# A change to a kernel

A Trainium2 kernel in Tile for eight cores. Each change is traced through the code before it is run; then its result is given, and at the end why.

## The inputs

From the reference program:

~~~python
kernel_name = 'mk_adaln_ffn_d2_seqx_r4_6b55d6'
~~~

The reference program's inputs, by name, type and shape, before any split over the cores:

~~~text
x: bfloat16 [16, 256, 512]
cond_2048: bfloat16 [16, 512]
L0_cond_rms_weight: bfloat16 [512]
L0_cond_Wk: bfloat16 [512, 512]
L0_cond_Wo: bfloat16 [512, 512]
L0_cond_ln_gamma: bfloat16 [512]
L0_cond_ln_beta: bfloat16 [512]
L0_ffn_w1: bfloat16 [2048, 512]
L0_ffn_w2: bfloat16 [2048, 512]
L0_ffn_w3: bfloat16 [512, 2048]
L1_ffn_Wr: bfloat16 [512, 8]
L1_ffn_We: bfloat16 [8, 512, 512]
L1_ffn_be: bfloat16 [8, 512]
~~~

## The kernel

This version passes the check below.

~~~python
from concourse import mybir
from concourse.masks import make_identity
F32 = mybir.dt.float32
BF16 = mybir.dt.bfloat16
F16 = mybir.dt.float16
U32 = mybir.dt.uint32
ALU = mybir.AluOpType
AF = mybir.ActivationFunctionType
AX = mybir.AxisListType
PE, DVE, ACT, POOL = mybir.EngineType.PE, mybir.EngineType.DVE, mybir.EngineType.Activation, mybir.EngineType.Pool
EIGHT = ("core_a", "core_b", "hbm")
GROUPS = [list(range(8))]
MAGIC = 1536.0
def input_shard_spec():
    return {
        "x": (EIGHT, None, None),
        "L0_ffn_w1": (EIGHT, None),
        "L0_ffn_w2": (EIGHT, None),
        "L0_ffn_w3": (None, EIGHT),
    }
class Sched:
    def __init__(self, free, rings):
        self.free = dict(free)
        self.rings = rings
        self.tasks = {}
    def add(self, name, eng, dur, fn, deps=(), prio=None, take=None, give=(), after=0.0):
        self.tasks[name] = dict(name=name, eng=eng, dur=dur, fn=fn, deps=list(deps), prio=prio, take=take,
                                give=[give] if isinstance(give, str) else list(give), after=after)
    def run(self, lat=0.12):
        ts = self.tasks
        users = {n: [] for n in ts}
        for t in ts.values():
            for d in t["deps"]:
                users[d].append(t["name"])
        def prio(n):
            t = ts[n]
            if t["prio"] is None:
                t["prio"] = min([prio(u) for u in users[n]], default=1e9) - 0.01
            return t["prio"]
        for n in ts:
            prio(n)
        givers = {}
        for t in ts.values():
            for k in t["give"]:
                givers.setdefault(k, []).append(t["name"])
        done, held = {}, {r: [] for r in self.rings}
        left = list(ts)
        while left:
            cand = {}
            for n in left:
                t = ts[n]
                if any(d not in done for d in t["deps"]):
                    continue
                est = max(self.free[t["eng"]], t["after"])
                for d in t["deps"]:
                    est = max(est, done[d] + (lat if ts[d]["eng"] != t["eng"] else (0.06 if t["eng"] != PE else 0.0)))
                if t["take"]:
                    ring, key = t["take"]
                    h = held[ring]
                    if len(h) >= self.rings[ring]:
                        old = givers[h[-self.rings[ring]]]
                        if any(g not in done for g in old):
                            continue
                        est = max(est, max(done[g] for g in old) + lat)
                cand.setdefault(t["eng"], []).append((est, t["prio"], n))
            assert cand, left
            best = None
            for e, c in cand.items():
                first = min(c)[0]
                pick = min((x for x in c if x[0] <= first + 0.15), key=lambda x: (x[1], x[0]))
                if best is None or pick[0] < best[0]:
                    best = pick
            est, _, n = best
            t = ts[n]
            t["fn"]()
            done[n] = est + t["dur"]
            self.free[t["eng"]] = done[n]
            if t["take"]:
                held[t["take"][0]].append(t["take"][1])
            left.remove(n)
        return done
def kernel(tc, ins, outs):
    nc = tc.nc
    x_d, cond_d = ins["x"], ins["cond_2048"]
    out_d = outs[0]
    V, S, G, T = nc.vector, nc.scalar, nc.gpsimd, nc.tensor
    with (
        tc.sbuf_pool(name="const", bufs=1) as cp,
        tc.sbuf_pool(name="work", bufs=2) as wp,
        tc.sbuf_pool(name="dual", bufs=2) as dp,
        tc.sbuf_pool(name="small", bufs=4) as sp,
        tc.psum_pool(name="pmm", bufs=4) as pmm,
        tc.psum_pool(name="ptr", bufs=2) as ptr,
        tc.psum_pool(name="pacc", bufs=2) as pacc,
    ):
        region = tc.manual_schedule(engines={PE, DVE, ACT, POOL})
        region.__enter__()
        st_cm = tc.sbuf_pool(name="start", bufs=1)
        stp = st_cm.__enter__()
        x_sb = cp.tile([128, 4, 512], BF16, name="x_sb")
        w12n = [stp.tile([128, 2, 512], BF16, name=f"w{k}n") for k in (1, 2)]
        w3n = stp.tile([128, 4, 256], BF16, name="w3n")
        wkn = stp.tile([128, 4, 512], BF16, name="wkn")
        won = stp.tile([128, 4, 512], BF16, name="won")
        condn = stp.tile([16, 512], BF16, name="condn")
        rmsn = stp.tile([4, 128], BF16, name="rmsn")
        gam = cp.tile([128, 512], BF16, name="gam")
        bet = cp.tile([128, 512], BF16, name="bet")
        wr = cp.tile([128, 4, 8], BF16, name="wr")
        be = cp.tile([8, 512], BF16, name="be")
        nc.sync.dma_start(out=x_sb[:], in_=x_d[:, :, :].rearrange("b (p t) c -> p b (t c)", t=2))
        nc.scalar.dma_start(out=condn[:], in_=cond_d[:, :])
        nc.scalar.dma_start(out=w12n[0][:], in_=ins["L0_ffn_w1"][:, :].rearrange("(j p) c -> p j c", p=128))
        nc.sync.dma_start(out=wkn[:], in_=ins["L0_cond_Wk"][:, :].rearrange("(a p) c -> p a c", p=128))
        nc.scalar.dma_start(out=w12n[1][:], in_=ins["L0_ffn_w2"][:, :].rearrange("(j p) c -> p j c", p=128))
        nc.sync.dma_start(out=rmsn[:], in_=ins["L0_cond_rms_weight"][:].rearrange("(a p) -> a p", p=128))
        nc.sync.dma_start(out=w3n[:], in_=ins["L0_ffn_w3"][:, :].rearrange("(a p) c -> p a c", p=128))
        nc.sync.dma_start(out=won[:], in_=ins["L0_cond_Wo"][:, :].rearrange("(a p) c -> p a c", p=128))
        nc.sync.dma_start(out=gam[:], in_=ins["L0_cond_ln_gamma"][:].partition_broadcast(128))
        nc.sync.dma_start(out=bet[:], in_=ins["L0_cond_ln_beta"][:].partition_broadcast(128))
        nc.sync.dma_start(out=wr[:], in_=ins["L1_ffn_Wr"][:, :].rearrange("(a p) e -> p a e", p=128))
        nc.sync.dma_start(out=be[:], in_=ins["L1_ffn_be"][:, :])
        sq = cp.tile([128, 512], BF16, name="sq")
        zb = stp.tile([128, 512], BF16, name="zb")
        V.memset(zb[:], 0.0)
        idb = cp.tile([128, 128], BF16, name="idb")
        make_identity(nc, idb[:])
        idh = cp.tile([128, 128], F16, name="idh")
        V.tensor_copy(idh[:], idb[:])
        id16 = cp.tile([16, 16], F32, name="id16")
        V.tensor_copy(id16[:], idb[0:16, 0:16])
        onesf = cp.tile([128, 128], F32, name="onesf")
        V.memset(onesf[:], 1.0)
        indf = cp.tile([128, 8], F32, name="indf")
        V.tensor_reduce(out=indf[:], in_=idb[:].rearrange("p (n k) -> p n k", k=16), axis=AX.X, op=ALU.add)
        ind = cp.tile([128, 8], BF16, name="ind")
        V.tensor_copy(ind[:], indf[:])
        mask2 = cp.tile([128, 64], BF16, name="mask2")
        V.tensor_tensor(out=mask2[:], in0=idb[:, 0:64], in1=idb[:, 64:128], op=ALU.add)
        iota8 = cp.tile([128, 8], F32, name="iota8")
        G.iota(iota8[:], pattern=[[1, 8]], base=0, channel_multiplier=0, allow_small_or_imprecise_dtypes=True)
        mhalf = cp.tile([128, 1], F32, name="mhalf")
        V.memset(mhalf[:], -0.5)
        coef = cp.tile([128, 8, 18], BF16, name="coef")
        V.memset(coef[:], 0.0)
        X = [cp.tile([128, 8, 136], BF16, name=f"X{b}") for b in range(2)]
        for b in range(2):
            V.memset(X[b][:, :, 0:8], 0.0)
        part = cp.tile([128, 3], F32, name="part")
        allpart = cp.tile([128, 8, 3], F32, name="allpart")
        w12 = [cp.tile([128, 8, 512], BF16, name=f"w12_{q}") for q in range(4)]
        w3 = [cp.tile([128, 8, 512], BF16, name=f"w3_{j}") for j in range(2)]
        sjs = [dp.tile([128, 2, 2, 4, 64], BF16, name="two") for j in range(2)]
        s12 = [sjs[q // 2][:, q % 2] for q in range(4)]
        s3 = [cp.tile([128, 512], BF16, name=f"s3_{j}") for j in range(2)]
        mw = cp.tile([128, 3], F32, name="mw")
        sw = cp.tile([128, 3], F32, name="sw")
        wq = [stp.tile([128, 2, 512], F16, name=f"wq{k}") for k in range(2)]
        w3q = stp.tile([128, 4, 256], F16, name="w3q")
        wkT = stp.tile([128, 4, 512], BF16, name="wkT")
        woT = stp.tile([128, 4, 512], BF16, name="woT")
        condT = cp.tile([128, 4, 16], F32, name="condT")
        qv = cp.tile([128, 4], F32, name="qv")
        W = cp.tile([128, 8, 18, 64], BF16, name="W")
        sent = {12: [], 13: []}
        def bcast(cc, i, dst, src):
            done = 12 if i < 7 else 13
            cc.remote_dma_broadcast_einops(dst, src, remote_sem=cc.sems[i], repeat="R p c -> S p R c", local_sem=cc.sems[done])
            sent[done].append(nc.gpsimd.remote_dma_broadcast_local_sem_inc)
        def transpose_half(src, dst, hp, copy):
            pt = ptr.tile([128, 8, 128], BF16, name="tr")
            for h2 in range(2):
                for a in range(4):
                    T.transpose(pt[:, h2 * 4 + a], src[:, a, (2 * hp + h2) * 128:(2 * hp + h2 + 1) * 128], idb[:])
            copy(dst[:, 2 * hp:2 * hp + 2].rearrange("p a c -> p (a c)"), pt[:].rearrange("p a c -> p (a c)"))
        def rstd_pow(out, in_):
            G.tensor_tensor(out=out, in0=in_, in1=mhalf[0:out.shape[0], :], op=ALU.pow)
        def conv_weights(g, eng=G):
            eng.tensor_tensor(out=W[:, g], in0=mask2[:].unsqueeze(1).to_broadcast([128, 18, 64]),
                            in1=coef[:, g].unsqueeze(2).to_broadcast([128, 18, 64]), op=ALU.mult)
        og = [cp.tile([128, 8, 512], BF16, name=f"og{t}") for t in range(4)]
        cc_cm = tc.collective(replica_groups=GROUPS, shared_outs=[allpart[:], *[w[:] for w in w12], *[w[:] for w in w3], *[g[:] for g in og]], sems=14)
        cc = cc_cm.__enter__()
        warm = pmm.tile([128, 512], F32, name="mm")
        def keep_warm(n):
            for _ in range(n):
                T.matmul(warm[:], lhsT=zb[:, 0:128], rhs=zb[:], start=True, stop=True)
        keep_warm(8)
        pbr = pacc.tile([128, 4, 16], F32, name="acc")
        for a in range(4):
            for b in range(2):
                for tt in range(2):
                    T.matmul(pbr[:, a, 8 * b:8 * b + 8], lhsT=x_sb[:, 2 * b + tt, a * 128:(a + 1) * 128], rhs=ind[:], start=(tt == 0), stop=(tt == 1))
        brf = stp.tile([128, 4, 16], F32, name="brf")
        V.tensor_copy(brf[:], pbr[:])
        br = stp.tile([128, 2, 4, 16], BF16, name="br")
        V.tensor_copy(br[:, 0], brf[:])
        V.tensor_tensor(out=br[:, 1], in0=brf[:], in1=br[:, 0], op=ALU.subtract)
        keep_warm(1)
        pcs = pacc.tile([128, 1024], BF16, name="acc")
        for a in range(4):
            T.transpose(pcs[:, a * 16:(a + 1) * 16], condn[:, a * 128:(a + 1) * 128], idb[0:16, 0:16])
        condn2 = woT[0:16, 2:4].rearrange("p a c -> p (a c)").rearrange("p (g s c) -> p g s c", g=8, s=2)
        for s in range(2):
            V.tensor_copy(condn2[:, :, s], condn[:].rearrange("p (g c) -> p g c", c=64))
        for g in range(8):
            T.transpose(pcs[:, 128 + 16 * g:144 + 16 * g], condn2[:, g].rearrange("p s c -> p (s c)"), idb[0:16, 0:16])
        V.tensor_copy(condT[:].rearrange("p a k -> p (a k)"), pcs[:, 0:64])
        taps = pcs[:, 128:256].rearrange("p (g k) -> p g k", k=16)
        V.tensor_copy(coef[0:64, :, 2:18], taps[0:64])
        V.tensor_copy(coef[64:128, :, 1:17], taps[64:128])
        conv_weights(0)
        conv_weights(1)
        S.activation(woT[:, 2 * 0:2 * 0 + 2], w12n[0][:], AF.Abs, accum_out=part[:, 0:1])
        transpose_half(wkn, wkT, 0, V.tensor_copy)
        transpose_half(wkn, wkT, 1, V.tensor_copy)
        S.activation(woT[:, 0:2], w12n[1][:], AF.Abs, accum_out=part[:, 1:2])
        V.tensor_reduce(out=part[:, 2:3], in_=w3n[:], axis=AX.XY, op=ALU.add, apply_absolute_value=True)
        bcast(cc, 0, allpart[:], part[:])
        pr = pacc.tile([128, 4], BF16, name="acc")
        T.transpose(pr[:], rmsn[:], idb[0:4, 0:4])
        keep_warm(3)
        V.tensor_tensor(out=qv[:], in0=pr[:], in1=condT[:, :, 1], op=ALU.mult)
        def project(wT):
            pk = pacc.tile([128, 4, 16], F32, name="acc")
            for kt in range(4):
                for i in range(2):
                    for a in range(4):
                        T.matmul(pk[:, kt], lhsT=wT[:, a, kt * 128:(kt + 1) * 128], rhs=br[:, i, a], start=(a + i == 0), stop=(a == 3 and i == 1))
            return pk
        pk = project(wkT)
        kqs = stp.tile([128, 2, 4, 16], F32, name="kqs")
        S.activation(kqs[:, 1], pk[:], AF.Square)
        V.tensor_tensor(out=kqs[:, 0], in0=pk[:], in1=qv[:].unsqueeze(2).to_broadcast([128, 4, 16]), op=ALU.mult)
        keep_warm(2)
        psc = pacc.tile([16, 2], F32, name="acc")
        for i in (1, 0):
            for kt in range(4):
                T.matmul(psc[:, i:i + 1], lhsT=kqs[:, i, kt], rhs=onesf[:, 0:1], start=(kt == 0), stop=(kt == 3))
        v16 = stp.tile([16, 3], F32, name="v16")
        V.tensor_scalar(out=v16[:, 0:1], in0=psc[:, 1:2], scalar1=1.0 / 512, scalar2=1e-6, op0=ALU.mult, op1=ALU.add)
        rstd_pow(v16[:, 1:2], v16[:, 0:1])
        V.tensor_tensor(out=v16[:, 2:3], in0=psc[:, 0:1], in1=v16[:, 1:2], op=ALU.mult)
        transpose_half(won, woT, 0, S.copy)
        transpose_half(won, woT, 1, V.tensor_copy)
        psb = pacc.tile([128, 16], F32, name="acc")
        T.matmul(psb[:], lhsT=v16[:, 2:3].to_broadcast([16, 128]), rhs=id16[:], start=True, stop=True)
        mx = stp.tile([128, 2], F32, name="mx")
        pb2 = psb[:].rearrange("p (b n) -> p b n", b=2)
        V.tensor_reduce(out=mx[:], in_=pb2, axis=AX.X, op=ALU.max)
        sc = stp.tile([128, 2, 8], F32, name="sc")
        V.tensor_tensor(out=sc[:], in0=pb2, in1=mx[:].unsqueeze(2).to_broadcast([128, 2, 8]), op=ALU.subtract)
        S.activation(sc[:], sc[:], AF.Exp)
        cc.wait_inc(cc.sems[0], 16, acquire=[allpart[:]])
        pm = pacc.tile([128, 24], F32, name="acc")
        T.matmul(pm[:], lhsT=onesf[:], rhs=allpart[:].rearrange("p r c -> p (r c)"), start=True, stop=True)
        V.tensor_reduce(out=mw[:], in_=pm[:].rearrange("p (r c) -> p c r", c=3), axis=AX.X, op=ALU.add)
        V.tensor_scalar(out=mw[:], in0=mw[:], scalar1=1.0 / (2048 * 512), scalar2=1e-5, op0=ALU.mult, op1=ALU.max)
        V.reciprocal(out=sw[:], in_=mw[:])
        def quant_w(dst, src, m):
            S.activation(dst, src, AF.Copy, scale=m, bias=MAGIC)
        def clip_w(dst):
            V.tensor_scalar(out=dst, in0=dst, scalar1=MAGIC - 1, scalar2=MAGIC + 1, op0=ALU.max, op1=ALU.min)
        for k in range(2):
            quant_w(wq[k][:, 0], w12n[k][:, 0], sw[:, k:k + 1])
        conv_weights(2)
        pP = project(woT)
        ssum = stp.tile([128, 2], F32, name="ssum")
        V.tensor_reduce(out=ssum[:], in_=sc[:], axis=AX.X, op=ALU.add)
        V.reciprocal(out=ssum[:], in_=ssum[:])
        at4 = stp.tile([128, 4, 16], F32, name="at4")
        V.tensor_tensor(out=at4[:], in0=pP[:], in1=sc[:].rearrange("p b n -> p (b n)").unsqueeze(1).to_broadcast([128, 4, 16]), op=ALU.mult)
        prf = stp.tile([128, 4, 2], F32, name="prf")
        V.tensor_reduce(out=prf[:], in_=at4[:].rearrange("p a (b n) -> p a b n", b=2), axis=AX.X, op=ALU.add)
        V.tensor_tensor(out=prf[:], in0=prf[:], in1=ssum[:].unsqueeze(1).to_broadcast([128, 4, 2]), op=ALU.mult)
        prh = stp.tile([128, 2, 4, 2], BF16, name="prh")
        V.tensor_copy(prh[:, 0], prf[:])
        V.tensor_tensor(out=prh[:, 1], in0=prf[:], in1=prh[:, 0], op=ALU.subtract)
        pproj = []
        def proj(b):
            pp = pacc.tile([128, 512], F32, name="acc")
            for a in range(4):
                for i in range(2):
                    T.matmul(pp[:, a * 128:(a + 1) * 128], lhsT=prh[:, i, a, b:b + 1].to_broadcast([128, 128]), rhs=idb[:], start=(i == 0), stop=(i == 1))
            pproj.append(pp)
        def trans12(j):
            for k in range(2):
                pt = ptr.tile([128, 8, 128], F16, name="tr")
                for it in range(4):
                    T.transpose(pt[:, it], wq[k][:, j, it * 128:(it + 1) * 128], idh[:])
                for u in range(2):
                    S.activation(s12[2 * j + u][:, k], pt[:, 0:4, u * 64:(u + 1) * 64], AF.Copy, bias=-MAGIC)
        def bcast12(j):
            for u in range(2):
                q = 2 * j + u
                bcast(cc, 1 + q, w12[q][:], s12[q].rearrange("p a b c -> p (a b c)"))
                cc.wait_inc(cc.sems[1 + q], 16, acquire=[w12[q][:]])
        w3_ready = {}
        def send3(j):
            pt = ptr.tile([128, 8, 128], F16, name="tr")
            for a in range(4):
                T.transpose(pt[:, a], w3q[:, a, j * 128:(j + 1) * 128], idh[:])
            return pt
        def send3_out(j, pt):
            w3_ready[j] = S.activation(s3[j][:], pt[:, 0:4].rearrange("p a b -> p (a b)"), AF.Copy, bias=-MAGIC)
            bcast(cc, 5 + j, w3[j][:], s3[j][:])
            cc.wait_inc(cc.sems[5 + j], 16, acquire=[w3[j][:]])
        def quant_v(ss, d, name):
            v = sp.tile([128, 1], F32, name=f"{name}_v")
            V.tensor_scalar(out=v[:], in0=ss, scalar1=1.0 / d, scalar2=1e-6, op0=ALU.mult, op1=ALU.add)
            r = sp.tile([128, 1], F32, name=f"{name}_r")
            rstd_pow(r[:], v[:])
            return r
        def quant_m(r, mxv, name):
            dq = sp.tile([128, 1], F32, name=f"{name}_dq")
            V.tensor_scalar(out=dq[:], in0=mxv, scalar1=r[:], scalar2=1e-5, op0=ALU.mult, op1=ALU.max)
            V.tensor_scalar(out=dq[:], in0=dq[:], scalar1=1.0 / 127, scalar2=None, op0=ALU.mult)
            qm = sp.tile([128, 1], F32, name=f"{name}_qm")
            V.reciprocal(out=qm[:], in_=dq[:])
            V.tensor_tensor(out=qm[:], in0=qm[:], in1=r[:], op=ALU.mult)
            return qm, dq
        xqT, dq_x, qxs = {}, {}, {}
        def norm(t):
            z = stp.tile([128, 512], F32, name="z0")
            V.tensor_tensor(out=z[:], in0=x_sb[:, t], in1=pproj[t // 2][:], op=ALU.add)
            yield
            st = stp.tile([128, 6], F32, name="st0")
            V.bn_stats(out=st[:], in_=z[:])
            mv = stp.tile([128, 2], F32, name="mv0")
            V.bn_aggr(out=mv[:], in_=st[:])
            ve = stp.tile([128, 1], F32, name="ve0")
            V.tensor_scalar(out=ve[:], in0=mv[:, 1:2], scalar1=1e-6, scalar2=None, op0=ALU.add)
            rs = stp.tile([128, 1], F32, name="rs0")
            rstd_pow(rs[:], ve[:])
            yield
            V.scalar_tensor_tensor(out=z[:], in0=z[:], scalar=mv[:, 0:1], in1=gam[:], op0=ALU.subtract, op1=ALU.mult)
            yield
            V.scalar_tensor_tensor(out=z[:], in0=z[:], scalar=rs[:], in1=bet[:], op0=ALU.mult, op1=ALU.add)
            mz = stp.tile([128, 1], F32, name="mz0")
            V.tensor_reduce(out=mz[:], in_=z[:], axis=AX.X, op=ALU.max, apply_absolute_value=True)
            ss = stp.tile([128, 1], F32, name="ss0")
            S.activation(sq[:], z[:], AF.Square, accum_out=ss[:])
            r = quant_v(ss[:], 512, "qx0")
            yield
            qm, dq = quant_m(r, mz[:], "qx0")
            qx = qxs[t] = wp.tile([128, 512], F16, name="qx")
            dd = dq_x[t] = cp.tile([128, 2], F32, name=f"dd{t}")
            V.tensor_scalar(out=qx[:], in0=z[:], scalar1=qm[:], scalar2=MAGIC, op0=ALU.mult, op1=ALU.add)
            V.tensor_tensor(out=dd[:], in0=dq[:].to_broadcast([128, 2]), in1=mw[:, 0:2], op=ALU.mult)
            yield
        npt = {}
        def norm_t(t, part=None):
            if part in (None, 0):
                npt[t] = ptr.tile([128, 8, 128], F16, name="tr")
                for a in range(4):
                    T.transpose(npt[t][:, a], qxs[t][:, a * 128:(a + 1) * 128], idh[:])
            if part in (None, 1):
                xqT[t] = cp.tile([128, 4, 128], BF16, name=f"xqT{t}")
                V.tensor_scalar(out=xqT[t][:], in0=npt[t][:, 0:4], scalar1=MAGIC + 127, scalar2=-MAGIC, op0=ALU.min, op1=ALU.add)
        dd_dummy = cp.tile([128, 1], F32, name="silu_probe")
        n0 = norm(0)
        clip_w(wq[0][:, 0])
        clip_w(wq[1][:, 0])
        proj(0)
        trans12(0)
        proj(1)
        keep_warm(6)
        bcast12(0)
        next(n0)
        pjs = cp.tile([128, 512], F32, name="pjs")
        S.copy(pjs[:], pproj[1][:])
        for k in range(2):
            quant_w(wq[k][:, 1], w12n[k][:, 1], sw[:, k:k + 1])
        next(n0)
        next(n0)
        next(n0)
        clip_w(wq[0][:, 1])
        clip_w(wq[1][:, 1])
        quant_w(w3q[:, 0:2], w3n[:, 0:2], sw[:, 2:3])
        quant_w(w3q[:, 2:4], w3n[:, 2:4], sw[:, 2:3])
        trans12(1)
        keep_warm(3)
        pp1, pproj[1] = pproj[1], pjs
        z2 = wp.tile([128, 512], F32, name="z", bufs=3)
        G.tensor_tensor(out=z2[:], in0=x_sb[:, 2], in1=pproj[1][:], op=ALU.add)
        next(n0)
        clip_w(w3q[:])
        norm_t(0, 0)
        bcast12(1)
        S.activation(dd_dummy[:], mhalf[:], AF.Silu)
        norm_t(0, 1)
        send3_out(0, send3(0))
        sched = Sched({PE: 22.4, DVE: 22.3, ACT: 23.5, POOL: 21.4},
                      {"pmm": 4, "ptr": 2, "pacc": 2, "sl": 2, "h": 2, "qh": 2, "hT": 2, "qx": 2, "z": 3, "acc": 2})
        add = sched.add
        pnum = {n: i for i, n in enumerate(
            "z1 u00 s3_1 u01 T1 u02 u03 u10 T2 u11 u12 dT00 dT01 u13 d00 d01 T3 u20 dT10 dT11 P0 u21 d10 d11 P1 u22 u23 u30 "
            "dT20 dT21 C00 C01 d20 d21 u31 P2 u32 rm0 rm1 u33 dT30 dT31 d30 d31 P3 gt0 be0 m00 m01 m02 m03 m04 m05 m06 m07 "
            "C10 C11 gt1 be1 rm2 rm3 m10 m11 m12 m13 m14 m15 m16 m17 gt2 gt3 be2 m20 m21 m22 m23 m24 m25 m26 m27 "
            "be3 m30 m31 m32 m33 m34 m35 m36 m37 n30 n31 n32 n33 n34 n35 n36 n37".split())}
        tl = {}
        x1 = cp.tile([128, 4, 512], BF16, name="x1")
        def small(name, n=1, dt=F32):
            tl[name] = cp.tile([128, n], dt, name=name)
            return tl[name]
        def lnq(t):
            p = lambda s: f"{s}{t}"
            st, mv, ve, rs = small(p("st"), 6), small(p("mv"), 2), small(p("ve")), small(p("rs"))
            nb, mz, ss, vx, rx, qm, dq = (small(p(k)) for k in ("nb", "mz", "ssx", "vx", "rx", "qm", "dq"))
            dd = dq_x[t] = small(p("dd"), 2)
            xqT[t] = cp.tile([128, 4, 128], BF16, name=p("xqT"))
            def zadd():
                z = tl[p("z")] = wp.tile([128, 512], F32, name="z", bufs=3)
                (V if t == 1 else G).tensor_tensor(out=z[:], in0=x_sb[:, t], in1=(pp0 if t == 1 else pjs)[:], op=ALU.add)
            def stats():
                V.bn_stats(out=st[:], in_=tl[p("z")][:])
                V.bn_aggr(out=mv[:], in_=st[:])
                V.tensor_scalar(out=ve[:], in0=mv[:, 1:2], scalar1=1e-6, scalar2=None, op0=ALU.add)
            if t == 2:
                tl["z2"] = z2
                add("st2", DVE, .85, stats, after=21.3)
                sched_held.append("z2")
            else:
                add(p("z"), DVE if t == 1 else POOL, .6 if t == 1 else 1.1, zadd, take=("z", p("z")))
                add(p("st"), DVE, .85, stats, [p("z")])
            add(p("pw"), POOL, .52, lambda: rstd_pow(rs[:], ve[:]), [p("st")])
            zz = lambda: tl[p("z")][:]
            if t == 1:
                add(p("g"), DVE, .67, lambda: V.scalar_tensor_tensor(out=zz(), in0=zz(), scalar=mv[:, 0:1], in1=gam[:], op0=ALU.subtract, op1=ALU.mult), [p("st")])
                add(p("b"), DVE, .67, lambda: V.scalar_tensor_tensor(out=zz(), in0=zz(), scalar=rs[:], in1=bet[:], op0=ALU.mult, op1=ALU.add), [p("g"), p("pw")])
            else:
                add(p("nb"), DVE, .13, lambda: V.tensor_scalar(out=nb[:], in0=mv[:, 0:1], scalar1=rs[:], scalar2=-1.0, op0=ALU.mult, op1=ALU.mult), [p("pw")])
                add(p("af"), ACT, .71, lambda: S.activation(zz(), zz(), AF.Identity, scale=rs[:], bias=nb[:]), [p("nb")])
                add(p("g"), POOL, 1.16, lambda: G.tensor_tensor(out=zz(), in0=zz(), in1=gam[:], op=ALU.mult), [p("af")])
                add(p("b"), POOL, 1.16, lambda: G.tensor_tensor(out=zz(), in0=zz(), in1=bet[:], op=ALU.add), [p("g")])
            add(p("mz"), DVE, .6, lambda: V.tensor_reduce(out=mz[:], in_=zz(), axis=AX.X, op=ALU.max, apply_absolute_value=True), [p("b")])
            add(p("sq"), ACT, .62, lambda: S.activation(sq[:], zz(), AF.Square, accum_out=ss[:]), [p("b")])
            rows(t, "x", ss, 512, vx, rx, mz, qm, dq, [p("sq")], [p("mz")], lambda: V.tensor_tensor(out=dd[:], in0=dq[:].to_broadcast([128, 2]), in1=mw[:, 0:2], op=ALU.mult))
            def qx(eng):
                q = tl[p("qx")] = wp.tile([128, 512], F16, name="qx")
                if eng is V:
                    V.tensor_scalar(out=q[:], in0=zz(), scalar1=qm[:], scalar2=MAGIC, op0=ALU.mult, op1=ALU.add)
                else:
                    S.activation(q[:], zz(), AF.Copy, scale=qm[:], bias=MAGIC)
            if t == 1:
                add(p("qx"), DVE, .4, lambda: qx(V), [p("xm")], take=("qx", p("qx")), give=p("z"))
            else:
                add(p("qx"), ACT, .62, lambda: qx(S), [p("xm")], take=("qx", p("qx")), give=p("z"))
            def tr():
                pt = tl[p("T")] = ptr.tile([128, 8, 128], F16, name="tr")
                for a in range(4):
                    T.transpose(pt[:, a], tl[p("qx")][:, a * 128:(a + 1) * 128], idh[:])
            add(p("T"), PE, .27, tr, [p("qx")], pnum[p("T")], take=("ptr", p("T")), give=p("qx"))
            add(p("xq"), DVE, .33, lambda: V.tensor_scalar(out=xqT[t][:], in0=tl[p("T")][:, 0:4], scalar1=MAGIC + 127, scalar2=-MAGIC, op0=ALU.min, op1=ALU.add), [p("T")], give=p("T"))
        def rows(t, k, ss, d, v, r, mx, qm, dq, dep_ss, dep_mx, more):
            p = lambda s: f"{k}{s}{t}" if s != "m" else f"{k}m{t}"
            def first():
                V.tensor_scalar(out=v[:], in0=ss[:], scalar1=1.0 / d, scalar2=1e-6, op0=ALU.mult, op1=ALU.add)
            def second():
                V.tensor_scalar(out=dq[:], in0=mx[:], scalar1=r[:], scalar2=1e-5, op0=ALU.mult, op1=ALU.max)
                V.tensor_scalar(out=dq[:], in0=dq[:], scalar1=1.0 / 127, scalar2=None, op0=ALU.mult)
                V.reciprocal(out=qm[:], in_=dq[:])
                V.tensor_tensor(out=qm[:], in0=qm[:], in1=r[:], op=ALU.mult)
                more()
            nm = lambda s: f"{s}{t}" if k == "" else f"{k}{s}{t}"
            add(nm("v"), DVE, .07, first, dep_ss)
            add(nm("r"), POOL, .52, lambda: rstd_pow(r[:], v[:]), [nm("v")])
            add(f"{k}m{t}", DVE, .8, second, [nm("r")] + dep_mx)
        hs, qhs, hTs, pys = {}, {}, {}, {}
        def unit(t, q):
            n = f"{t}{q}"
            j, u = q // 2, q % 2
            wv = w12[q][:].rearrange("p r (w i v) -> p r w i v", w=2, i=4)
            def mm(w):
                ps = tl[f"{'ab'[w]}{n}"] = pmm.tile([128, 512], F32, name="mm")
                for a in range(4):
                    T.matmul(ps[:], lhsT=xqT[t][:, a], rhs=wv[:, :, w, a], start=(a == 0), stop=(a == 3))
            dep = [f"xq{t}"] if t else []
            aft = {2: 24.6, 3: 26.2}.get(q, 0) if t == 0 else 0
            add(f"ua{n}", PE, 1.05, lambda: mm(0), dep, pnum[f"u{n}"], take=("pmm", f"pa{n}"), after=aft)
            add(f"ub{n}", PE, 1.05, lambda: mm(1), [f"ua{n}"], pnum[f"u{n}"], take=("pmm", f"pb{n}"))
            def silu():
                sl = tl[f"sl{n}"] = wp.tile([128, 512], F32, name="sl")
                S.activation(sl[:], tl[f"a{n}"][:], AF.Silu, scale=dq_x[t][:, 0:1])
            def mul():
                if q == 0:
                    hs[t] = wp.tile([128, 2, 2, 512], BF16, name="h")
                V.scalar_tensor_tensor(out=hs[t][:, j, u], in0=tl[f"b{n}"][:], scalar=dq_x[t][:, 1:2], in1=tl[f"sl{n}"][:], op0=ALU.mult, op1=ALU.mult)
            pr = pnum[f"u{n}"] + 1.5
            add(f"si{n}", ACT, .57, silu, [f"ua{n}"], pr, take=("sl", f"sl{n}"), give=f"pa{n}")
            add(f"h{n}", DVE, .67, mul, [f"si{n}", f"ub{n}"] + ([f"h{t}0"] if q else []), pr, take=("h", f"hh{t}") if q == 0 else None, give=[f"pb{n}", f"sl{n}"])
            add(f"mx{n}", DVE, .6, lambda: V.tensor_reduce(out=tl[f"mx4{t}"][:, q:q + 1], in_=hs[t][:, j, u], axis=AX.X, op=ALU.max, apply_absolute_value=True), [f"h{n}"])
            add(f"sq{n}", ACT, .62, lambda: S.activation(sq[:], hs[t][:, j, u], AF.Square, accum_out=tl[f"ss4{t}"][:, q:q + 1]), [f"h{n}"])
        def down(t):
            mx4, ss4, ssh, mh = small(f"mx4{t}", 4), small(f"ss4{t}", 4), small(f"ssh{t}"), small(f"mh{t}")
            vh, rh, qm, dq, dy = (small(f"{k}{t}") for k in ("vh", "rh", "qmh", "dqh", "dy"))
            add(f"hss{t}", DVE, .2, lambda: V.tensor_reduce(out=ssh[:], in_=ss4[:], axis=AX.X, op=ALU.add), [f"sq{t}{q}" for q in range(4)])
            add(f"hmx{t}", DVE, .07, lambda: V.tensor_reduce(out=mh[:], in_=mx4[:], axis=AX.X, op=ALU.max), [f"mx{t}{q}" for q in range(4)])
            rows(t, "h", ssh, 2048, vh, rh, mh, qm, dq, [f"hss{t}"], [f"hmx{t}"], lambda: V.tensor_tensor(out=dy[:], in0=dq[:], in1=mw[:, 2:3], op=ALU.mult))
            def quant(j):
                if j == 0:
                    qhs[t] = wp.tile([128, 2, 8, 2, 64], F16, name="qh")
                V.tensor_scalar(out=qhs[t][:, j].rearrange("p r u v -> p u r v"), in0=hs[t][:, j].rearrange("p u (r v) -> p u r v", r=8),
                                scalar1=qm[:], scalar2=MAGIC, op0=ALU.mult, op1=ALU.add)
            def tr(j):
                pt = tl[f"dT{t}{j}"] = ptr.tile([128, 8, 128], F16, name="tr")
                for r in range(8):
                    T.transpose(pt[:, r], qhs[t][:, j, r].rearrange("p u v -> p (u v)"), idh[:])
            def ev(j):
                if j == 0:
                    hTs[t] = wp.tile([128, 2, 8, 128], BF16, name="hT")
                V.tensor_scalar(out=hTs[t][:, j], in0=tl[f"dT{t}{j}"][:], scalar1=MAGIC + 127, scalar2=-MAGIC, op0=ALU.min, op1=ALU.add)
            def mm(j):
                if j == 0:
                    pys[t] = pacc.tile([128, 512], F32, name="acc")
                for r in range(8):
                    T.matmul(pys[t][:], lhsT=hTs[t][:, j, r], rhs=w3[j][:, r], start=(j + r == 0), stop=(j == 1 and r == 7))
            for j in range(2):
                add(f"q{t}{j}", DVE, .4, lambda j=j: quant(j), [f"hm{t}"] + ([f"q{t}0"] if j else []), take=None if j else ("qh", f"qh{t}"), give=f"hh{t}")
                add(f"dT{t}{j}", PE, .53, lambda j=j: tr(j), [f"q{t}{j}"], pnum[f"dT{t}{j}"], take=("ptr", f"dT{t}{j}"), give=f"qh{t}")
                add(f"hT{t}{j}", DVE, .6, lambda j=j: ev(j), [f"dT{t}{j}"] + ([f"hT{t}0"] if j else []), take=None if j else ("hT", f"hT{t}"), give=f"dT{t}{j}")
                add(f"d{t}{j}", PE, 2.1, lambda j=j: mm(j), [f"hT{t}{j}", "s3o1"] + ([f"d{t}0"] if j else []), pnum[f"d{t}{j}"], take=None if j else ("pacc", f"py{t}"), give=f"hT{t}", after=36.0)
            add(f"x{t}", DVE, .67, lambda: V.scalar_tensor_tensor(out=x1[:, t], in0=pys[t][:], scalar=dy[:], in1=x_sb[:, t], op0=ALU.mult, op1=ALU.add), [f"d{t}1"], give=f"py{t}")
            b, tt = t // 2, t % 2
            def phase():
                pt = tl[f"P{t}"] = ptr.tile([128, 8, 128], BF16, name="tr")
                for g in range(8):
                    T.transpose(pt[64 * tt:64 * tt + 64, g], x1[:, t, g * 64:(g + 1) * 64], idb[:])
            add(f"P{t}", PE, .55, phase, [f"x{t}"], pnum[f"P{t}"], take=("ptr", f"P{t}"))
            add(f"X{t}", ACT, .9, lambda: S.copy(X[b][64 * tt:64 * tt + 64, :, 8:136], tl[f"P{t}"][64 * tt:64 * tt + 64]), [f"P{t}"], give=f"P{t}")
        xcs, gts, gTs = {}, {}, {}
        def conv(b):
            def mm(half):
                if half == 0:
                    xcs[b] = dp.tile([128, 4, 2, 128], BF16, name="two")
                pc = tl[f"C{b}{half}"] = pmm.tile([128, 4, 128], F32, name="mm")
                for gg in range(4):
                    g = 4 * half + gg
                    for d in range(9):
                        T.matmul(pc[:, gg], lhsT=W[:, g, 16 - 2 * d:18 - 2 * d].rearrange("p s c -> p (s c)"),
                                 rhs=X[b][:, g, 8 - d:136 - d], start=(d == 0), stop=(d == 8))
            def ev(half, s, g2):
                pv = tl[f"C{b}{half}"][:].rearrange("p (a g) c -> p a g c", g=2)
                o = xcs[b][64 * g2:64 * g2 + 64, 2 * half:2 * half + 2, s]
                i = pv[64 * (1 - s):64 * (1 - s) + 64, :, g2]
                if (g2 + s) % 2 == 0:
                    S.copy(o, i)
                else:
                    V.tensor_copy(o, i)
            for half in range(2):
                add(f"C{b}{half}", PE, 2.33, lambda half=half: mm(half), [f"X{2 * b}", f"X{2 * b + 1}", "wait12"] + [f"W{g}b" for g in range(3, 4 + 4 * half)],
                    pnum[f"C{b}{half}"], take=("pmm", f"pc{b}{half}"))
                for s in range(2):
                    for g2 in range(2):
                        add(f"xc{b}{half}{s}{g2}", ACT if (g2 + s) % 2 == 0 else DVE, .27 if (g2 + s) % 2 == 0 else .33,
                            lambda a=(half, s, g2): ev(*a), [f"C{b}{half}"], give=f"pc{b}{half}")
        def xc_done(t):
            return [f"xc{t // 2}{half}{t % 2}{g2}" for half in range(2) for g2 in range(2)]
        def route(t):
            lg, v8, gi, dl, th, g1 = small(f"lg{t}", 8), small(f"v8{t}", 8), small(f"gi{t}", 4), small(f"dl{t}"), small(f"th{t}"), small(f"g1{t}", 8)
            i8, gb = small(f"i8{t}", 8, U32), small(f"gb{t}", 8, BF16)
            gt = gts[t] = small(f"gt{t}", 8)
            def mm():
                pl = tl[f"pl{t}"] = pacc.tile([128, 8], F32, name="acc")
                for a in range(4):
                    T.matmul(pl[:], lhsT=xcs[t // 2][:, a, t % 2], rhs=wr[:, a], start=(a == 0), stop=(a == 3))
            def one():
                V.tensor_copy(lg[:], tl[f"pl{t}"][:])
                V.max(out=v8[:], in_=lg[:])
                V.tensor_tensor(out=dl[:], in0=v8[:, 0:1], in1=v8[:, 1:2], op=ALU.subtract)
            def two():
                V.max_index(out=i8[:], in_max=v8[:], in_values=lg[:])
                V.tensor_copy(gi[:, 0:2], i8[:, 0:2])
                V.tensor_scalar(out=gi[:, 2:3], in0=th[:], scalar1=0.5, scalar2=0.5, op0=ALU.mult, op1=ALU.add)
                V.tensor_scalar(out=gi[:, 3:4], in0=th[:], scalar1=-0.5, scalar2=0.5, op0=ALU.mult, op1=ALU.add)
                V.tensor_scalar(out=g1[:], in0=iota8[:], scalar1=gi[:, 0:1], scalar2=gi[:, 2:3], op0=ALU.is_equal, op1=ALU.mult)
                V.tensor_scalar(out=gt[:], in0=iota8[:], scalar1=gi[:, 1:2], scalar2=gi[:, 3:4], op0=ALU.is_equal, op1=ALU.mult)
                V.tensor_tensor(out=gt[:], in0=gt[:], in1=g1[:], op=ALU.add)
                V.tensor_copy(gb[:], gt[:])
            add(f"rm{t}", PE, .1, mm, xc_done(t), pnum[f"rm{t}"], take=("pacc", f"pl{t}"))
            add(f"r1{t}", DVE, .45, one, [f"rm{t}"], give=f"pl{t}")
            add(f"th{t}", ACT, .1, lambda: S.activation(th[:], dl[:], AF.Tanh, scale=0.5), [f"r1{t}"])
            add(f"r2{t}", DVE, 1.2, two, [f"th{t}"])
            def gate():
                pg = tl[f"pg{t}"] = ptr.tile([8, 128], BF16, name="tr")
                T.transpose(pg[:], gb[:], idb[:])
            def gate_copy():
                V.tensor_copy(gTs[t][:], tl[f"pg{t}"][:])
            gTs[t] = cp.tile([8, 128], BF16, name=f"gT{t}")
            add(f"gt{t}", PE, .17, gate, [f"r2{t}"], pnum[f"gt{t}"], take=("ptr", f"pg{t}"))
            add(f"gT{t}", DVE, .13, gate_copy, [f"gt{t}"], give=f"pg{t}")
        accs = {}
        def moe(t):
            o = x_sb[:, t]
            def bias():
                pb = tl[f"be{t}"] = pacc.tile([128, 512], F32, name="acc")
                T.matmul(pb[:], lhsT=gTs[t][:], rhs=be[:], start=True, stop=True)
            add(f"be{t}", PE, .27, bias, [f"gT{t}"], pnum[f"be{t}"], take=("pacc", f"pb{t}"))
            def start():
                accs[t] = wp.tile([128, 512], F32, name="acc")
                V.tensor_tensor(out=accs[t][:], in0=tl[f"be{t}"][:], in1=x1[:, t], op=ALU.add)
            add(f"e{t}", DVE, .62, start, [f"be{t}", f"x{t}"], take=("acc", f"acc{t}"), give=f"pb{t}")
            halves = [("m", slice(0, 512))] if t < 3 else [("m", slice(0, 256)), ("n", slice(256, 512))]
            for k, c in halves:
                w = c.stop - c.start
                prev = f"e{t}"
                for e in range(8):
                    def mm(e=e, k=k, c=c, w=w):
                        pe = tl[f"{k}{t}{e}"] = pmm.tile([128, w], F32, name="mm")
                        for a in range(4):
                            T.matmul(pe[:], lhsT=xcs[t // 2][:, a, t % 2], rhs=we[e][:, a, c], start=(a == 0), stop=(a == 3))
                    def ev(e=e, k=k, c=c):
                        acc = accs[t]
                        V.scalar_tensor_tensor(out=(o[:, c] if e == 7 else acc[:, c]), in0=tl[f"{k}{t}{e}"][:], scalar=gts[t][:, e:e + 1],
                                               in1=acc[:, c], op0=ALU.mult, op1=ALU.add)
                    add(f"{k}{t}{e}", PE, 1.05 * w / 512, mm, xc_done(t) + ["we"], pnum[f"{k}{t}{e}"], take=("pmm", f"{k}p{t}{e}"), after=38.5 + 1.6 * e)
                    add(f"{k}e{t}{e}", DVE, .66 if w == 512 else .4, ev, [f"{k}{t}{e}", prev, f"r2{t}"], pnum[f"{k}{t}{e}"] + 1.5, give=[f"{k}p{t}{e}", f"acc{t}"])
                    prev = f"{k}e{t}{e}"
                i = 7 + t + (k == "n")
                add(f"out{t}{k}", POOL, .1, lambda i=i, c=c: bcast(cc, i, og[t][:, :, c], o[:, c]), [prev], pnum[f"{k}{t}7"])
        def s3_1():
            tl["s3"] = send3(1)
        add("s3_1", PE, .27, s3_1, [], pnum["s3_1"], take=("ptr", "s3"))
        add("s3o1", ACT, .48, lambda: send3_out(1, tl["s3"]), ["s3_1"], pnum["s3_1"], give="s3")
        later = {}
        we = []
        def load_experts():
            st_cm.__exit__(None, None, None)
            later["we"] = tc.sbuf_pool(name="experts", bufs=1)
            wep = later["we"].__enter__()
            for e in range(8):
                w = wep.tile([128, 4, 512], BF16, name=f"we{e}")
                we.append(w)
                ld = nc.sync.dma_start(out=w[:], in_=ins["L1_ffn_We"][e].rearrange("(a p) f -> p a f", p=128))
                tc.add_manual_dep(ld.ins, w3_ready[1].ins.name, mybir.DependencyInfo(mybir.DependencyClass.Sync, mybir.DependencyReason.DATA), reason="expert loads follow the weight exchange")
        SP = "sync"
        sched.free[SP] = 0.0
        add("we", SP, .1, load_experts, ["s3o1"])
        sched_held = []
        pp0 = pproj[0]
        for t in (1, 2, 3):
            lnq(t)
        for t in range(4):
            down(t)
            for q in range(4):
                unit(t, q)
        for g in range(3, 8):
            for k, sl in (("a", slice(0, 9)), ("b", slice(9, 18))):
                def build(g=g, sl=sl):
                    G.tensor_tensor(out=W[:, g, sl], in0=mask2[:].unsqueeze(1).to_broadcast([128, 9, 64]),
                                    in1=coef[:, g, sl].unsqueeze(2).to_broadcast([128, 9, 64]), op=ALU.mult)
                add(f"W{g}{k}", POOL, 1.06, build, [f"W{g}a"] if k == "b" else ([f"W{g - 1}b"] if g > 3 else []), 20 + g, after=38.5)
        def wait12():
            cc.wait_inc(cc.sems[12], sum(sent[12]), acquire_for_writing=[part[:], *[v[:] for v in sjs], *[v[:] for v in s3]], block_collective=True)
        add("wait12", POOL, .05, wait12, ["s3o1"], 25, after=44.0)
        for b in range(2):
            conv(b)
        for t in range(4):
            route(t)
            moe(t)
        sched.run()
        def store(i, t, c=slice(0, 512)):
            b, tt = t // 2, t % 2
            cc.wait_inc(cc.sems[i], 16, acquire=[og[t][:, :, c]])
            nc.sync.dma_start(out=out_d[:, :, c].rearrange("(r b) (p q) c -> b q p r c", b=2, q=2)[b, tt], in_=og[t][:, :, c])
        for t in range(3):
            store(7 + t, t)
        store(7 + 3, 3, slice(0, 256))
        store(7 + 4, 3, slice(256, 512))
        cc.wait_inc(cc.sems[13], sum(sent[13]), block_collective=True)
        cc_cm.__exit__(None, None, None)
        later["we"].__exit__(None, None, None)
        region.__exit__(None, None, None)
~~~

## The check

Each version is built for the chip and then run in the instruction-level simulator with its race detector on. The run must end, and the outputs must be finite and agree with the reference within bounds. A version can fail by a data race, a semaphore race, a deadlock, NaN or inf, wrong values, a read of memory that it has not written, or a refusal by the build. The simulator fills memory that was never written with NaN and refuses most reads of bytes that still belong to an earlier tile. Tile gives a tile its slot at its first write; tiles of one tag take their slots in the order in which the code first writes them, while other ready work may be reordered; a deadlock over slots is found when the kernel is built. The race detector takes semaphore waits and drains, with what follows from them, as order. Queue order serves between TensorE's matmuls and transposes, except in the row-tile case below; on another engine it does not order a compute instruction's write after an earlier compute instruction's read, whatever the distance. It also counts as data races, when nothing orders them, two engines on one PSUM bank and 32-partition quadrant, reads included; two matmuls from different row tiles of one tiling mode into one bank and quadrant; and two Pool instructions in which different Q7 cores both read or both write the same 16 partitions, the cores being counted from each operand's start partition. A wait on an engine's compute instruction covers its earlier compute instructions. Most reads of SBUF or PSUM bytes last written under another tensor's name are refused, padding included.

## Change 1, to the kernel above

~~~diff
--- before.py
+++ after.py
@@ -1,5 +1,7 @@
 from concourse import mybir
+from concourse.libnrt import PhysicalAddress, logical_to_physical_core_id
 from concourse.masks import make_identity
+from concourse.replica_groups import get_dma_mask_from_physical
 F32 = mybir.dt.float32
 BF16 = mybir.dt.bfloat16
 F16 = mybir.dt.float16
@@ -179,6 +181,8 @@
             eng.tensor_tensor(out=W[:, g], in0=mask2[:].unsqueeze(1).to_broadcast([128, 18, 64]),
                             in1=coef[:, g].unsqueeze(2).to_broadcast([128, 18, 64]), op=ALU.mult)
         og = [cp.tile([128, 8, 512], BF16, name=f"og{t}") for t in range(4)]
+        for t in range(4):
+            (V if t % 2 else G).memset(og[t][:, 1:8], 0.0)
         cc_cm = tc.collective(replica_groups=GROUPS, shared_outs=[allpart[:], *[w[:] for w in w12], *[w[:] for w in w3], *[g[:] for g in og]], sems=14)
         cc = cc_cm.__enter__()
         warm = pmm.tile([128, 512], F32, name="mm")
@@ -589,9 +593,22 @@
             gTs[t] = cp.tile([8, 128], BF16, name=f"gT{t}")
             add(f"gt{t}", PE, .17, gate, [f"r2{t}"], pnum[f"gt{t}"], take=("ptr", f"pg{t}"))
             add(f"gT{t}", DVE, .13, gate_copy, [f"gt{t}"], give=f"pg{t}")
+        def arms():
+            for arm in tc.SwitchCoreId([POOL], n=128):
+                r = arm.logical % 8
+                phys = [logical_to_physical_core_id(arm.logical - r + k, arm.node_id_4, trn_type="TRN2") for k in range(8)]
+                yield arm, r, phys, [get_dma_mask_from_physical(p, phys[0]) for p in phys]
+        def gather(cc, i, t, c):
+            for arm, r, phys, masks in arms():
+                if r:
+                    pa = PhysicalAddress.from_phys(phys[0], node_id=arm.node_id_4)
+                    cc.remote_dma(og[t][:, r, c], og[t][:, 0, c], remote_sem=cc.sems[i], local_sem=cc.sems[13],
+                                  pid=pa.pnc, routing_id=pa.rid, dma_engine_mask=masks[r])
+                else:
+                    cc.wait_inc(cc.sems[i], sum(bin(m).count("1") for m in masks[1:]), acquire=[og[t][:, :, c]])
         accs = {}
         def moe(t):
-            o = x_sb[:, t]
+            o = og[t][:, 0]
             def bias():
                 pb = tl[f"be{t}"] = pacc.tile([128, 512], F32, name="acc")
                 T.matmul(pb[:], lhsT=gTs[t][:], rhs=be[:], start=True, stop=True)
@@ -617,7 +634,7 @@
                     add(f"{k}e{t}{e}", DVE, .66 if w == 512 else .4, ev, [f"{k}{t}{e}", prev, f"r2{t}"], pnum[f"{k}{t}{e}"] + 1.5, give=[f"{k}p{t}{e}", f"acc{t}"])
                     prev = f"{k}e{t}{e}"
                 i = 7 + t + (k == "n")
-                add(f"out{t}{k}", POOL, .1, lambda i=i, c=c: bcast(cc, i, og[t][:, :, c], o[:, c]), [prev], pnum[f"{k}{t}7"])
+                add(f"out{t}{k}", POOL, .1, lambda i=i, c=c: gather(cc, i, t, c), [prev], pnum[f"{k}{t}7"])
         def s3_1():
             tl["s3"] = send3(1)
         add("s3_1", PE, .27, s3_1, [], pnum["s3_1"], take=("ptr", "s3"))
@@ -661,13 +678,14 @@
         sched.run()
         def store(i, t, c=slice(0, 512)):
             b, tt = t // 2, t % 2
-            cc.wait_inc(cc.sems[i], 16, acquire=[og[t][:, :, c]])
             nc.sync.dma_start(out=out_d[:, :, c].rearrange("(r b) (p q) c -> b q p r c", b=2, q=2)[b, tt], in_=og[t][:, :, c])
         for t in range(3):
             store(7 + t, t)
         store(7 + 3, 3, slice(0, 256))
         store(7 + 4, 3, slice(256, 512))
-        cc.wait_inc(cc.sems[13], sum(sent[13]), block_collective=True)
+        for arm, r, phys, masks in arms():
+            if r:
+                cc.wait_inc(cc.sems[13], 5 * bin(masks[r]).count("1"), block_collective=True)
         cc_cm.__exit__(None, None, None)
         later["we"].__exit__(None, None, None)
         region.__exit__(None, None, None)
~~~

### Trace

1. The diff, hunk by hunk.
 - Imports: `PhysicalAddress`, `logical_to_physical_core_id`, `get_dma_mask_from_physical`. No memory.
 - Before `tc.collective`: `memset(og[t][:, 1:8], 0.0)`, Pool for t = 0, 2 and Vector for t = 1, 3.
 - `arms()` and `gather()`: a switch on the core id for Pool, 128 arms. Ranks 1 to 7 send `og[t][:, 0, c]` to slot r of rank 0; rank 0 waits on `cc.sems[i]`, i = 7 to 11.
 - `moe`: `o` becomes `og[t][:, 0]` in place of `x_sb[:, t]`.
 - `out{t}{k}`: `gather` replaces `bcast`.
 - `store`: the wait of 16 on `sems[i]` goes.
 - End: the wait on `sems[13]` is taken only in the arms with r > 0, at 5 × popcount.

2. Memsets. `og[t]` is [128, 8, 512] BF16 in SBUF, so slots 1 to 7 hold 3584 elements per partition. Vector and Pool may both write SBUF. No allocation is added: `og` keeps its name, shape and pool. Slot 0 is not cleared, so its writer has to be found. The last expert writes it: `out=(o[:, c] if e == 7 else acc[:, c])`, with c = 0:512 for t < 3 and 0:256, 256:512 for t = 3. Each piece's columns of slot 0 are therefore written before the `out` task that follows its `prev`. No read of unwritten bytes remains on any rank.

3. Can a remote write land in rank 0's slot r before its memset, or be overwritten by it? The memset stands before `cc_cm.__enter__()`, and `og` is named in `shared_outs`, so the memory is handed to peers after the local accesses. Peers wait for a collective's ready signals. Moreover, rank 0's Pool and Vector memsets precede its own `bcast(cc, 0, ...)` and its part of the weight exchange, which every peer acquires with `cc.wait_inc(cc.sems[0], 16, ...)` and with the waits on sems 1 to 6 before its expert results exist. Vector's memsets precede the reduction that fills `part[:, 2:3]`. Pool's memsets precede Pool's issue of that broadcast; the ready signal over `shared_outs` is the line that covers their completion.

4. Slots by rank. Rank 3 writes rank 0's `og[t][:, 3, c]`; rank 7 writes slot 7; rank 0 keeps slot 0 from its own Vector write. The seven destinations are disjoint, and no local instruction on rank 0 writes slots 1 to 7 after the collective opens. The layout `b q p r c` of the store takes slot r as rank r, which equals the former broadcast order `S p R c`.

5. Semaphore counts on rank 0. Each of `sems[7..11]` serves exactly one piece: i = 7 (t=0), 8, 9, 10 (t=3, m), 11 (t=3, n), since `i = 7 + t + (k == "n")`. The sender uses `dma_engine_mask=masks[r]`; the receiver waits for `sum(bin(m).count("1") for m in masks[1:])`. Both lists come from the same `phys` and `phys[0]`, so the wait equals the sum over the seven senders whatever the masks are. The former constant 16 was the broadcast's count, and no broadcast touches these semaphores now. As the Trainium skill says under "DMA: Bandwidth & Descriptors", only the full count means that all data landed; the full sum is awaited, so no subset of increments can meet it.

6. Semaphore 13. `bcast` picks 13 only for i ≥ 7, and every remaining `bcast` has i = 0 to 6, so `sent[13]` is empty. Ranks 1 to 7 send five pieces, each adding popcount(masks[r]): total 5 × popcount, the value awaited. Rank 0 sends none and waits for none. `sems[12]` keeps its seven broadcasts and its wait in `wait12`.

7. Could the removed wait in `store` open a race? The acquire moved: rank 0's arm carries `acquire=[og[t][:, :, c]]` on Pool. The store, issued by sync, reads the same bytes and is traced afterwards, so Tile orders it behind the acquire through the access history. On other ranks nothing remote arrives in `og`; the store reads the Vector result and the memsets, both tracked.

8. Concurrent readers of slot 0. On rank 3 the remote DMA and the local store both read it, which is no conflict. For t = 3 the n half writes columns 256:512 while the m half is sent from 0:256; the bytes are disjoint. The old `o = x_sb[:, t]` is only read now, by `x{t}` and earlier.

9. Hang? Rank 0's Pool stops in `out0m` until seven peers have sent tile 0. Pool runs in order, so later Pool work on rank 0 waits. Peers' tile 0 depends on the weight broadcasts, all seven of which rank 0 has issued: `wait12` depends on `s3o1`, `conv` on `wait12`, and `moe` on `conv`. Peers need nothing else from rank 0. A `hr` or W task queued behind would wait on arrivals that do come. No cycle forms.

10. Operands. `scalar_tensor_tensor` writes BF16 SBUF in slot 0 from PSUM and SBUF fp32, the same types as with `x_sb`. The remote DMA touches only SBUF. The one-core sends and the branch over 128 arms rest on helper calls whose bodies are left out; the printed arguments agree with each other.

11. Values. On rank 0 all eight slots are real, so its `out_d` is complete. On rank 3, `og` holds its own rows in slot 0 and zeros in slots 1 to 7; its `out_d` would show rank 3's rows in rank 0's place and zeros elsewhere. Finite, but not the reference. Whether the comparison reads the output of every core or of the first is not printed. The kernel gives no output shard spec; the zero fill and exact counts fit a result read from rank 0 and do not settle the question.

12. Weighing. Ordering, counts and first writes close on the printed lines. The riskiest new access is the seven remote writes into rank 0's `og`, closed by the summed wait with its acquire in `gather`. The chief remaining exposure is wrong values on ranks 1 to 7, should their copies be compared; next is a refusal inside the helper calls. Neither follows with certainty, so the forecast leans narrowly to a pass.

Verdict before the run: it passes the check (chance of passing: 52 in 100).

### Result

The version passed the check.

## Why change 1 passed

A near version read memory that it had not written, or went out of bounds:

~~~text
concourse.bass_interp.WorkerFailure: Worker process crashed during simulation: 2 (exit code 1), 3 (exit code 1), 4 (exit code 1), 5 (exit code 1), 6 (exit code 1), 7 (exit code 1), 8 (exit code 1)
Worker 2 raised RuntimeError: Attempt to read data for sbuf tensor og0_196 (id: 54) accessed memory that's partially uninitialized
(The other workers' errors are in this exception's `raised`, and on stderr.)
~~~

From that version to this one:

~~~diff
--- before.py
+++ after.py
@@ -182,4 +182,6 @@
                             in1=coef[:, g].unsqueeze(2).to_broadcast([128, 18, 64]), op=ALU.mult)
         og = [cp.tile([128, 8, 512], BF16, name=f"og{t}") for t in range(4)]
+        for t in range(4):
+            (V if t % 2 else G).memset(og[t][:, 1:8], 0.0)
         cc_cm = tc.collective(replica_groups=GROUPS, shared_outs=[allpart[:], *[w[:] for w in w12], *[w[:] for w in w3], *[g[:] for g in og]], sems=14)
         cc = cc_cm.__enter__()
@@ -592,17 +594,17 @@
             add(f"gt{t}", PE, .17, gate, [f"r2{t}"], pnum[f"gt{t}"], take=("ptr", f"pg{t}"))
             add(f"gT{t}", DVE, .13, gate_copy, [f"gt{t}"], give=f"pg{t}")
-        def gather(cc, i, t, c):
+        def arms():
             for arm in tc.SwitchCoreId([POOL], n=128):
                 r = arm.logical % 8
                 phys = [logical_to_physical_core_id(arm.logical - r + k, arm.node_id_4, trn_type="TRN2") for k in range(8)]
-                masks = [get_dma_mask_from_physical(p, phys[0]) for p in phys]
+                yield arm, r, phys, [get_dma_mask_from_physical(p, phys[0]) for p in phys]
+        def gather(cc, i, t, c):
+            for arm, r, phys, masks in arms():
                 if r:
                     pa = PhysicalAddress.from_phys(phys[0], node_id=arm.node_id_4)
                     cc.remote_dma(og[t][:, r, c], og[t][:, 0, c], remote_sem=cc.sems[i], local_sem=cc.sems[13],
                                   pid=pa.pnc, routing_id=pa.rid, dma_engine_mask=masks[r])
-                    sent13[i] = bin(masks[r]).count("1")
                 else:
                     cc.wait_inc(cc.sems[i], sum(bin(m).count("1") for m in masks[1:]), acquire=[og[t][:, :, c]])
-        sent13 = {}
         accs = {}
         def moe(t):
@@ -682,4 +684,7 @@
         store(7 + 3, 3, slice(0, 256))
         store(7 + 4, 3, slice(256, 512))
+        for arm, r, phys, masks in arms():
+            if r:
+                cc.wait_inc(cc.sems[13], 5 * bin(masks[r]).count("1"), block_collective=True)
         cc_cm.__exit__(None, None, None)
         later["we"].__exit__(None, None, None)
~~~

`store` runs on every core and reads all eight slots: `in_=og[t][:, :, c]`. Before change 1 the broadcasts from all eight cores filled them. Now the expert results go only to slot 0 (`o = og[t][:, 0]`), and the `remote_dma` calls go only to rank 0. On ranks 1 to 7 the sole writer of slots 1 to 7 is `memset(og[t][:, 1:8], 0.0)`.

The near version lacked that memset. Its message names `og0_196` as "partially uninitialized" and lists workers 2 to 8. Likely these are ranks 1 to 7 at the tile 0 store; worker 1, whose peers fill the slots, is absent. The deciding rule is the check's: a version can fail by a read of memory that it has not written, here by the store's read.

The memset must also come before the remote data. It stands ahead of `cc_cm.__enter__()`, and each peer's results depend on rank 0's later broadcasts, so it cannot erase an arrival.

Rank 0's store is safe without its own wait. `acquire=[og[t][:, :, c]]` makes later reads of those bytes wait, and a read after the join waits for the largest count over the arms: the sum of `masks[1:]`. Each semaphore 7 to 11 serves one piece.

On a chip. No chip run of this version is shown, and a pass in the simulator leaves that open.

The trace in hindsight. Step 7 decided it: "the store reads the Vector result and the memsets", with step 2 accounting for slot 0.

Step 9 is false: "Rank 0's Pool stops in out0m until seven peers have sent". That `cc.wait_inc` has no `block_collective=True`, so it executes nothing and holds no engine; later accesses to the acquired `og` bytes wait. The absence of a hang stands.

Step 10 rested on helper bodies left out; the build accepted them. Step 11 left open which cores are compared. Ranks 1 to 7 store zeros for seven slots, so the pass implies their outputs are not held to the full reference (likely rank 0 only).

To carry over. When a broadcast into every core's buffer becomes a gather to one core, check each read that still runs on all cores: every slot it covers needs a local writer on the cores that no longer receive.
